# A change to a kernel

A Trainium2 kernel in raw Bass. Each change is traced through the code before it is run; then its result is given, and at the end why.

## The inputs

From the reference program:

~~~python
kernel_name = 'mk_pixart_seq_d4_seqx_r8_9d4382'
~~~

The reference program's inputs, by name, type and shape:

~~~text
x: float32 [16, 56, 128]
cond_1024: float32 [16, 128]
ctx_1024: float32 [16, 1500, 128]
L0_xcond_ln_gamma: float32 [128]
L0_xcond_ln_beta: float32 [128]
L0_xcond_Wq: float32 [128, 128]
L0_xcond_Wk: float32 [128, 128]
L0_xcond_Wv: float32 [128, 128]
L0_xcond_router_W: float32 [384, 3]
L0_xcond_router_b: float32 [3]
L0_xcond_e_w1: float32 [3, 384, 256]
L0_xcond_e_b1: float32 [3, 256]
L0_xcond_e_w2: float32 [3, 256, 128]
L0_xcond_e_b2: float32 [3, 128]
L0_xcond_gate_w1: float32 [384, 128]
L0_xcond_gate_b1: float32 [128]
L0_xcond_gate_w2: float32 [128, 128]
L0_xcond_gate_b2: float32 [128]
L0_xcond_out_w: float32 [128, 128]
L0_xcond_out_b: float32 [128]
L1_xcond_Wq: float32 [128, 128]
L1_xcond_bq: float32 [128]
L1_xcond_Wkv: float32 [128, 256]
L1_xcond_bkv: float32 [256]
L1_xcond_Wp: float32 [128, 128]
L1_xcond_bp: float32 [128]
L1_xcond_Wss_q: float32 [128, 256]
L1_xcond_bss_q: float32 [256]
L1_xcond_Wss_kv: float32 [128, 256]
L1_xcond_bss_kv: float32 [256]
L2_xcond_W_mod: float32 [128, 768]
L2_xcond_b_mod: float32 [768]
L2_xcond_W_qkv: float32 [128, 384]
L2_xcond_b_qkv: float32 [384]
L2_xcond_W_proj: float32 [128, 128]
L2_xcond_b_proj: float32 [128]
L2_xcond_W_qc: float32 [128, 128]
L2_xcond_b_qc: float32 [128]
L2_xcond_W_kvc: float32 [128, 256]
L2_xcond_b_kvc: float32 [256]
L2_xcond_W_cproj: float32 [128, 128]
L2_xcond_b_cproj: float32 [128]
L2_xcond_W_mlp1: float32 [128, 512]
L2_xcond_b_mlp1: float32 [512]
L2_xcond_W_mlp2: float32 [512, 128]
L2_xcond_b_mlp2: float32 [128]
L3_xcond_ln1_g: float32 [128]
L3_xcond_ln1_b: float32 [128]
L3_xcond_aff1_w: float32 [128, 256]
L3_xcond_aff1_b: float32 [256]
L3_xcond_ln2_g: float32 [128]
L3_xcond_ln2_b: float32 [128]
L3_xcond_aff2_w: float32 [128, 256]
L3_xcond_aff2_b: float32 [256]
L3_xcond_sa_qw: float32 [128, 128]
L3_xcond_sa_qb: float32 [128]
L3_xcond_sa_kw: float32 [128, 128]
L3_xcond_sa_kb: float32 [128]
L3_xcond_sa_vw: float32 [128, 128]
L3_xcond_sa_vb: float32 [128]
L3_xcond_sa_ow: float32 [128, 128]
L3_xcond_sa_ob: float32 [128]
L3_xcond_ca_qw: float32 [128, 128]
L3_xcond_ca_qb: float32 [128]
L3_xcond_ca_kw: float32 [128, 128]
L3_xcond_ca_kb: float32 [128]
L3_xcond_ca_vw: float32 [128, 128]
L3_xcond_ca_vb: float32 [128]
L3_xcond_ca_ow: float32 [128, 128]
L3_xcond_ca_ob: float32 [128]
L3_xcond_ffn_w1: float32 [128, 512]
L3_xcond_ffn_b1: float32 [512]
L3_xcond_ffn_w2: float32 [512, 128]
L3_xcond_ffn_b2: float32 [128]
~~~

## The kernel

This version passes the check below. Parts that the changes do not touch are left out, as marked.

~~~python
from contextlib import ExitStack
import concourse.bass as bass
from concourse import mybir
F32 = mybir.dt.float32
F16 = mybir.dt.float16
ALU = mybir.AluOpType
ACT = mybir.ActivationFunctionType
AX = mybir.AxisListType
B, T, D = 16, 56, 128
S = 1500
C = 12
KC = S // C
NT = 3
TC = C // NT
TK = S // NT
NH, DH = 16, 8
HG = 4
NG = NH // HG
GW = HG * T
PW = 2 * T
NP = NH // 2
R = B * T
HR = R // 2
# ... lines 24 to 30 stand in the diff
SC_RING = 3
MX_BANK, MX_RING = 3, 3
# ... lines 33 to 42 left out
MAXES = [2, 3, 2, 3, 2, 2, 3, 2, 3, 2, 0, 0]
SHIFT_SLOT = 11
# ... lines 45 to 53 stand in the diff
    "L1_xcond_Wq", "L1_xcond_Wkv", "L1_xcond_Wp", "L1_xcond_Wss_q", "L1_xcond_Wss_kv",
    "L2_xcond_W_mod", "L2_xcond_W_qkv", "L2_xcond_W_proj", "L2_xcond_W_qc", "L2_xcond_W_kvc", "L2_xcond_W_cproj",
# ... lines 56 to 74 left out
 GAMMA_1, BETA_1, GAMMA_2, BETA_2) = range(14)
NM = 14
def build(nc, x, cond, ctx, w, out, layers=4):
    with ExitStack() as stack:
        sems = {}
        def sem(name):
            if name not in sems:
                sems[name] = stack.enter_context(nc.semaphore(name))
            return sems[name]
        def sb(name, shape, dt=F32):
            return stack.enter_context(nc.sbuf_tensor(name, shape, dt))
        PS = stack.enter_context(nc.psum_tensor("PS", [128, 8, 512], F32))
# ... lines 87 to 107 left out
        half = sb("half", [128, 8])
        ident = sb("ident", [128, 128])
# ... lines 110 to 116 stand in the diff
        to_sums = sb("to_sums", [128, 2, D])
        parity = sb("parity", [PW, 2])
        pair_mask = sb("pair_mask", [PW, 2, D])
# ... lines 120 to 122 left out
        condT = sb("condT", [128, B])
        silu_t = sb("silu_t", [128, B])
# ... lines 125 to 131 stand in the diff
        cxT = sb("cxT", [128, S])
        v_sb = sb("v_sb", [KC, 2, C, NP, VW])
# ... lines 134 to 141 left out
        stats = sb("stats", [KC, C, 6])
        aggr = sb("aggr", [KC, C, 2])
        norm_b = sb("norm_b", [KC, 2, 2, C])
# ... lines 145 to 154 stand in the diff
        acc = sb("acc", [128, 2, 2, T])
# ... lines 156 to 165 stand in the diff
        sum0 = sb("sum0", [T, 2])
        rec0 = sb("rec0", [T, 2])
        km_b = q_parts[:, 0:2 * R].rearrange("p (a h t) -> p a h t", a=2, h=NH)
# ... lines 169 to 174 left out
        def ge(eng, name, value=1):
            if not (isinstance(value, int) and value <= 0):
                eng.wait_ge(sem(name), value)
# ... lines 178 to 197 left out
        def pipeline(eng, first, body):
            def at(b, i=None):
                return (b, b // 2, b % 2) if i is None else (2 * i + b, i + b // 2, b % 2)
            first()
            for b in range(2):
                body(*[at(b + k) for k in range(4)])
            with eng.Fori(1, B // 2 - 2) as i:
                for b in range(2):
                    body(*[at(b + k, i) for k in range(4)])
            for b in range(B - 4, B):
# ... lines 208 to 213 stand in the diff
        def rows_of(t, b):
            return t[:, bass.ds(b * T, T)]
# ... lines 216 to 237 left out
        CROSS_Q = {
# ... lines 239 to 242 left out
        SELF = {
# ... lines 244 to 256 left out
        def vector_loads(eng, names, signal):
            for name in names:
# ... lines 259 to 262 left out
                eng.dma_start(vrows[n:n + k, :], v.rearrange("(k p) -> k p", p=128)).then_inc(sem(signal), 16)
        @block.sync
        def _(sp):
            sp.dma_start(xrows[:, :, :], x.rearrange("b t d -> (b t) d").rearrange("(k p) d -> p k d", p=PW))\
              .then_inc(sem("x_loaded"), 16)
            sp.dma_start(cond_sb[:, :], cond).then_inc(sem("cond_loaded"), 16)
# ... lines 269 to 271 left out
            for layer in range(layers):
                n0 = B * (layer - 1)
                def load(batch):
                    b, i, p = batch
                    if layer == 1 and isinstance(b, int) and b < 2:
                        ge(sp, "ev_ready", B - 3 + b)
                        ge(sp, "bn_done", B - 3 + b)
                    else:
                        ge(sp, "cxT_ready", NT * (n0 + b - 1))
                    sp.dma_start(cx[:, p, :, :], ctx[bass.ds(b, 1)].rearrange("o (p c) d -> (o p) c d", p=KC))\
                      .then_inc(sem(f"cx_loaded{p}"), 16)
# ... lines 283 to 287 left out
                if layer == 0:
# ... lines 289 to 294 left out
                    for e in range(E):
                        sp.dma_start(w1[:, e, :, :], w["L0_xcond_e_w1"][e].rearrange("(k p) n -> p k n", p=128))\
                          .then_inc(sem("w_loaded"), 16)
                        sp.dma_start(w2[:, e, :, :], w["L0_xcond_e_w2"][e].rearrange("(k p) n -> p k n", p=128))\
                          .then_inc(sem("w_loaded"), 16)
                    with sp.Fori(1, B // 4) as i:
# ... lines 301 to 343 stand in the diff
                    q_for(batch, q_st, "q_loaded")
                def q_max(batch):
                    ge(sp, "max_ready", UNITS * (n0 + batch[0] - 1))
                    q_for(batch, q_mx, "q_mx_loaded")
                def first():
                    stack_q(0, "q_first")
                    q_max((0, 0, 0))
                    q_scores((0, 0, 0))
                    q_max((1, 0, 1))
# ... lines 353 to 366 stand in the diff
              .then_inc(sem("stored"), 16)
            sp.wait_ge(sem("stored"), 16)
        @block.gpsimd
        def _(pool):
            pool.memset(ident[:, :], 0.0).then_inc(sem("ident_zero"), 1)
# ... lines 372 to 378 left out
            pool.affine_select(out=ident[:, :], in_=ident[:, :], compare_op=ALU.not_equal, fill=1.0,
                               base=0, pattern=[[-1, 128]], channel_multiplier=1).then_inc(sem("ident_done"), 1)
# ... lines 381 to 393 stand in the diff
            with pool.Fori(1, B // 2) as i:
                for p in range(2):
# ... lines 396 to 414 left out
            def cross_copies(layer, rest):
                cr = cross_of(layer)
                n0 = B * cr["n"]
                def copies(batch):
                    b, i, p = batch
                    if cr["norm"] is not None:
                        ge(pool, "cx_normed", n0 + b - 1)
                        pool.tensor_copy(norm_b[:, p, 0, :], mean_all[:, bass.ds(b, 1), :].rearrange("p o c -> p (o c)"))\
                            .then_inc(sem("norm_copied"), 1)
                        pool.tensor_copy(norm_b[:, p, 1, :],
                                         rstd_all[:, cr["norm"], bass.ds(b, 1), :].rearrange("p o c -> p (o c)"))\
                            .then_inc(sem("norm_copied"), 1)
                    if cr["mod"]:
                        ge(pool, "cxT_done", NT * (b - 1))
                        pool.tensor_copy(mod_b[:, p, :], mod[:, KV_SCALE:KV_SHIFT + 1, bass.ds(b, 1)]
# ... lines 430 to 441 stand in the diff
                    last.then_inc(sem("cx_normed"), 1)
                if not rest:
# ... lines 444 to 451 left out
                def attend(batch, following, behind, third):
# ... lines 453 to 460 left out
            if layers > 1:
# ... lines 462 to 464 left out
                for p in range(2):
                    pool.memset(v_sb[:, p, :, :, 2 * DH:VW], 1.0).then_inc(sem("v_ones"), 1)
# ... lines 467 to 475 left out
        def _(act):
# ... lines 477 to 479 left out
            def norm_steps(k):
# ... lines 481 to 483 left out
                for u in range(2):
                    act.wait_ge(sem("ln_var"), 2 * k + u + 1)
                    act.activation(std8[:, u, :], PS[0:PW, 4 + u, 0:RT // 2], ACT.Sqrt,
                                   bias=eps[0:PW, LNS[k][1]:LNS[k][1] + 1]).then_inc(sem("ln_std"), 1)
# ... lines 488 to 494 left out
            def copy_ctx(batch, t):
                b, i, p, r = batch
                act.wait_ge(sem("cxT0_ready"), NT * b + t + 1)
                if t == 0:
                    ge(act, "s0_ready", b)
                act.activation(cxT[:, TK * t:TK * t + TK], PS[:, 6, 0:TK], ACT.Copy).then_inc(sem("cxT0_done"), 1)
# ... lines 501 to 512 left out
            def copy_evidence(batch):
                b, i, p, r = batch
                act.wait_ge(sem("evT_ready"), b + 1)
                act.activation(rows_of(A[6], b), PS[:, 3 * p, 0:T], ACT.Copy).then_inc(sem("evT_done"), 1)
# ... lines 517 to 533 left out
            def preparation(layer):
                cr = cross_of(layer)
                n0 = B * cr["n"]
                def misc(batch, k, bank=MISC_BANK):
# ... lines 538 to 540 left out
                    if kind == "T":
                        act.wait_ge(sem("cxT_ready"), NT * n + t + 1)
                        dst = cxT[:, TK * t:TK * t + TK]
                        if cr["mod"]:
                            if t == 0:
                                act.wait_ge(sem("mod_copied"), b + 1)
                            act.activation(dst, PS[:, bank, 0:TK], ACT.Identity, scale=mod_b[:, p, 0:1],
                                           bias=mod_b[:, p, 1:2]).then_inc(sem("cxT_done"), 1)
                        else:
# ... lines 550 to 556 stand in the diff
                        act.wait_ge(sem("v_ready"), NT * n + t + 1)
                        act.activation(v_sb[:, p, TC * t:TC * t + TC, :, 0:2 * DH],
                                       PS[0:KC, bank, :].rearrange("p (c r d) -> p c r d", c=TC, r=NP), ACT.Copy)\
# ... lines 560 to 585 left out
            def cross(layer):
                cr = cross_of(layer)
# ... lines 588 to 602 stand in the diff
                        n = C * (n0 + b) + c
                        if c == 0 and following:
                            misc(following, SLOT_MISC[0][1])
                        ge(act, "pv_done", n - (RING - 1))
                        for u in range(2):
                            act.wait_ge(sem("scores_ready"), 2 * n + u + 1)
                            act.activation(probs[:, c % RING, u * HR:(u + 1) * HR],
# ... lines 610 to 616 stand in the diff
                def exponentials(batch):
# ... lines 618 to 621 left out
                def back(batch):
# ... lines 623 to 626 left out
                    act.activation(pT_b, PS[0:PW, 4, 0:NP * T], ACT.Copy).then_inc(sem("spT_done"), 1)
# ... lines 628 to 655 left out
        def _(pe):
            mm = pe.matmul
            def linear(dst, weights, rows, signal):
# ... lines 659 to 661 left out
                last.then_inc(sem(signal), 1)
            def half_of(t):
                return lambda u: halves(t)[:, u, :]
            pe.wait_ge(sem("ident_done"), 1)
# ... lines 666 to 669 left out
            def norm_steps(k):
# ... lines 671 to 673 left out
                for u in range(2):
                    mm(pair(0)[:, u, :], mean_w[:, :], halves(X)[:, u, :], start=True, stop=True).then_inc(sem("ln_mean"), 1)
# ... lines 676 to 763 left out
            def preparation(layer):
                cr = cross_of(layer)
                n0 = B * cr["n"]
                def misc(batch, k, bank=MISC_BANK):
# ... lines 768 to 776 left out
                            pe.wait_ge(sem("k_lo_done"), NT * n + wt + 1)
                        else:
                            ge(pe, {"T": "cxT_done", "V": "v_done"}[was], NT * n + wt + 1)
                    if kind == "T":
                        if t == 0:
                            if cr["norm"] is None:
                                pe.wait_ge(sem(f"cx_loaded{p}"), 16 * (B // 2 * cr["n"] + i + 1))
# ... lines 784 to 789 left out
                    elif kind == "K":
                        pe.wait_ge(sem("cxT_done"), NT * n + t + 1)
                        mm(PS[:, bank, 0:TK], cr["kw"], cxT[:, TK * t:TK * t + TK], start=True, stop=True)\
                            .then_inc(sem("k_ready"), 1)
                    else:
                        pe.wait_ge(sem("cxT_done"), NT * n + t + 1)
# ... lines 796 to 799 left out
                        last.then_inc(sem("v_ready"), 1)
# ... lines 801 to 842 left out
            def cross(layer):
                cr = cross_of(layer)
                n0 = B * cr["n"]
                wq_, _, src, signal = CROSS_Q[layer]
# ... lines 847 to 849 left out
                    pe.wait_ge(sem("ln_done"), 8)
# ... lines 851 to 877 stand in the diff
                    b, i, p = batch
                    n = C * (n0 + b) + c
                    pe.wait_ge(sem("exp_done"), 2 * (n + 1))
                    if c % TC == 0:
                        pe.wait_ge(sem("v_done"), NT * (n0 + b) + c // TC + 1)
# ... lines 883 to 890 left out
                def join_pair(i, behind):
                    pe.wait_ge(sem("attn_read"), n0 + 2 * i + 2)
                    if behind:
                        pe.wait_ge(sem("k_hi_done"), NT * (n0 + behind[0]) + 2)
                        pe.wait_ge(sem("k_lo_done"), NT * (n0 + behind[0]) + 2)
# ... lines 896 to 900 left out
                def scores(batch, c):
                    b, i, p = batch
                    n = C * (n0 + b) + c
# ... lines 904 to 915 stand in the diff
                    shift((0, 0, 0))
                def attend(batch, following, behind, _):
# ... lines 918 to 922 left out
                    for c in range(C):
                        if c:
                            scores(batch, c)
                        elif before:
                            values(before, C - 2)
# ... lines 928 to 935 stand in the diff
                            of_next, k = SLOT_MISC[c]
                            if joins and k == 5:
                                pe.wait_ge(sem("attn_out"), PAIRS * cr["n"] + i)
                            if following if of_next else behind:
                                misc(following if of_next else behind, k)
# ... lines 941 to 947 stand in the diff
                        if following and c == SHIFT_SLOT:
                            shift(following)
# ... lines 950 to 955 left out
                linear(pair(0), [cr["ow"]], [half_of(A[5])], "co_ready")
# ... lines 957 to 963 stand in the diff
                def turn(batch):
# ... lines 965 to 985 left out
                def values(batch):
# ... lines 987 to 1001 left out
                def back(b):
                    turn(b)
# ... lines 1004 to 1014 stand in the diff
                linear(pair(0), [W[f[2]][:, k, :] for k in range(4)], [half_of(A[5 + k]) for k in range(4)], "ffn_ready")
# ... lines 1016 to 1036 left out
        def _(dve):
            chain = [0]
            def then(instruction):
                chain[0] += 1
                instruction.then_inc(sem("dve_chain"), 1)
                dve.wait_ge(sem("dve_chain"), chain[0])
            dve.wait_ge(sem("xT_ready"), 1)
            dve.tensor_copy(halves(X), pair(0)).then_inc(sem("x_in"), 1)
# ... lines 1045 to 1056 left out
            norm_steps(0)
            dve.wait_ge(sem("ident_done"), 1)
# ... lines 1059 to 1065 stand in the diff
                dve.tensor_copy(pair_mask[:, h // 2, :].rearrange("p (g m d) -> p g m d", g=NG, m=HG)[:, :, h, :],
                                parity[:, h % 2:h % 2 + 1].unsqueeze(2).to_broadcast([PW, NG, DH]))\
                   .then_inc(sem("dve_consts"), 1)
            tiles = ident[:, :].rearrange("p (j i) -> p j i", j=4)
# ... lines 1070 to 1073 left out
            dve.tensor_tensor(head_mask[:, :], head_mask[:, :], head_one[:, :], ALU.add).then_inc(sem("dve_consts"), 1)
# ... lines 1075 to 1104 left out
            def modulate(dst, scale, shift, signal, k):
                dve.wait_ge(sem("ln_done"), 2 * (k + 1))
                then(dve.tensor_tensor(by_batch(dst), by_batch(XH), spread(scale), ALU.mult))
                dve.tensor_tensor(by_batch(dst), by_batch(dst), spread(shift), ALU.add).then_inc(sem(signal), 1)
# ... lines 1109 to 1166 left out
            def preparation(layer):
                cr = cross_of(layer)
                n0 = B * cr["n"]
                def k_low(batch, k, bank=MISC_BANK):
                    kind, t = MISC[k]
                    if kind != "K":
                        return
# ... lines 1174 to 1180 stand in the diff
                       .then_inc(sem("k_lo_done"), 1)
# ... lines 1182 to 1207 left out
            for k in range(2 * E + 1):
# ... lines 1209 to 1214 left out
                dve.scalar_tensor_tensor(out=(OALL, A[3])[k % 2][:, :], in0=A[8][:, :], scalar=1.0, in1=A[7][:, :],
                                         op0=ALU.add, op1=ALU.mult).then_inc(sem("hid_done"), 1)
# ... lines 1217 to 1220 left out
                if k >= 2 and k % 2 == 0:
# ... lines 1222 to 1227 left out
                    else:
                        then(dve.tensor_tensor(A[9][:, :], A[9][:, :], A[e][:, :], ALU.mult))
                        dve.tensor_tensor(A[6][:, :], A[6][:, :], A[9][:, :], ALU.add).then_inc(sem("expert_done"), 1)
# ... lines 1231 to 1236 left out
            dve.scalar_tensor_tensor(out=X[:, :], in0=A[8][:, :], scalar=0.5, in1=X[:, :],
                                     op0=ALU.mult, op1=ALU.add).then_inc(sem("x0"), 1)
            dve.wait_ge(sem("x0"), 1)
            def cross(layer):
                cr = cross_of(layer)
                n0 = B * cr["n"]
                _, qb, _, _ = CROSS_Q[layer]
# ... lines 1244 to 1254 stand in the diff
                    last.then_inc(sem("q_split"), 1)
# ... lines 1256 to 1264 stand in the diff
                    n = n0 + b
                    def step(instruction, k):
                        instruction.then_inc(sem("split_chain"), 1)
                        dve.wait_ge(sem("split_chain"), 2 * n + k)
                    dve.wait_ge(sem("max_done"), UNITS * (n + 1))
                    step(dve.tensor_reduce(mneg[:, :], mx[:, :, :], AX.X, ALU.max), 1)
# ... lines 1271 to 1279 stand in the diff
                    dve.wait_ge(sem("pv_done"), C * (n + 1))
                    pv = PS[:, PV_BANK, 0:2 * PW].rearrange("p (k h t) -> p k h t", k=2, h=2)
# ... lines 1282 to 1284 left out
                    dve.scalar_tensor_tensor(out=acc[:, :, p, :], in0=pv[:, :, 1, :], scalar=head_mask[:, 1:2],
                                             in1=acc[:, :, p, :], op0=ALU.mult, op1=ALU.add).then_inc(sem("attn_read"), 1)
                def divide(i):
                    n = PAIRS * cr["n"] + i
                    dve.wait_ge(sem("pair_ready"), n + 1)
                    dve.reciprocal(orec[:, :], PS[:, MISC_BANK, PW:2 * PW]).then_inc(sem("orec_done"), 1)
# ... lines 1291 to 1297 left out
                def attend(batch, following, behind, _):
# ... lines 1299 to 1301 left out
                    for c in range(C):
                        if c == 0 and not start:
                            finish((b - 1, None, 1 - p))
                        tiles = list(range(u, u + MAXES[c])) if following else []
# ... lines 1306 to 1320 left out
                dve.wait_ge(sem("attn_out"), PAIRS * (cr["n"] + 1))
                dve.tensor_scalar(A[5][:, :], OALL[:, :], cr["vb"], None, ALU.add).then_inc(sem("attn_all"), 1)
                dve.wait_ge(sem("co_ready"), layer)
                done = {1: "x1", 2: "x2_cross", 3: "x3_cross"}[layer]
                dve.scalar_tensor_tensor(out=halves(X), in0=pair(0), scalar=cr["ob"], in1=halves(X),
                                         op0=ALU.add, op1=ALU.add).then_inc(sem(done), 1)
                dve.wait_ge(sem(done), 1)
            def self_attention(layer):
                s, _, bs, _, ob = SELF[layer]
# ... lines 1330 to 1333 left out
                dve.tensor_scalar(halves(A[6]), pair(3), bs[1], None, ALU.add).then_inc(sem("self_qkv"), 1)
                def front(batch):
# ... lines 1336 to 1344 left out
                    dve.tensor_reduce(mx_u, sc, AX.X, ALU.max).then_inc(sem("ss_max"), 1)
# ... lines 1346 to 1350 left out
                def back(batch):
# ... lines 1352 to 1356 left out
                    dve.tensor_tensor(rows_of(OALL, b), PS[:, 7, 0:T], orec[:, 0:T], ALU.mult).then_inc(sem("so_out"), 1)
                def both(b, n, beside):
                    front(n)
                    ahead(k_low, beside[0:1], SELF_BANK)
                    back(b)
# ... lines 1362 to 1368 stand in the diff
                    then(dve.tensor_tensor(by_batch(A[7]), by_batch(A[7]), spread(GATE_A), ALU.mult))
                    dve.tensor_tensor(X[:, :], X[:, :], A[7][:, :], ALU.add).then_inc(sem("x2_self"), 1)
                    dve.wait_ge(sem("x2_self"), 1)
                else:
                    dve.scalar_tensor_tensor(out=halves(X), in0=pair(0), scalar=ob, in1=halves(X),
                                             op0=ALU.add, op1=ALU.add).then_inc(sem("x3_self"), 1)
                    dve.wait_ge(sem("x3_self"), 1)
            def ffn(layer):
                f = FFN[layer]
                ge(dve, "ffn_ready", layer - 1)
                if layer == 2:
                    then(dve.tensor_scalar(halves(CEN), pair(0), col(f[3]), None, ALU.add))
                    then(dve.tensor_tensor(by_batch(CEN), by_batch(CEN), spread(GATE_M), ALU.mult))
                    dve.tensor_tensor(X[:, :], X[:, :], CEN[:, :], ALU.add).then_inc(sem("x2"), 1)
                else:
                    dve.scalar_tensor_tensor(out=halves(X), in0=pair(0), scalar=col(f[3]), in1=halves(X),
                                             op0=ALU.add, op1=ALU.add).then_inc(sem("x3"), 1)
                dve.wait_ge(sem(f"x{layer}"), 1)
            if layers > 1:
                norm_steps(1)
                modulate(A[4], Q_SCALE, Q_SHIFT, "L1_xq", 1)
# ... lines 1390 to 1409 stand in the diff
                dve.tensor_copy(xrows[:, 4 * k:4 * k + 4, :], PS[0:PW, 4 + k, :].rearrange("p (c d) -> p c d", c=4))\
                   .then_inc(sem("rows_out"), 1)
# ... lines 1412 to 1426 left out
~~~

## The check

Each version is built for the chip and then run in the instruction-level simulator with its race detector on. The run must end, and the outputs must be finite and agree with the reference within bounds. A version can fail by a data race, a semaphore race, a deadlock, NaN or inf, wrong values, a read of memory that it has not written, or a refusal by the build. The simulator fills memory that was never written with NaN and refuses most reads of bytes that still belong to an earlier tile. The race detector takes semaphore waits and drains, with what follows from them, as order. Queue order serves between TensorE's matmuls and transposes, except in the row-tile case below; on another engine it does not order a compute instruction's write after an earlier compute instruction's read, whatever the distance. It also counts as data races, when nothing orders them, two engines on one PSUM bank and 32-partition quadrant, reads included; two matmuls from different row tiles of one tiling mode into one bank and quadrant; and two Pool instructions in which different Q7 cores both read or both write the same 16 partitions, the cores being counted from each operand's start partition. A wait on an engine's compute instruction covers its earlier compute instructions. Most reads of SBUF or PSUM bytes last written under another tensor's name are refused, padding included.

## Change 1, to the kernel above

~~~diff
--- before.py
+++ after.py
@@ -24,7 +24,8 @@
 RT = R // PW
 E = 3
 DFF = 4 * D
-ROWS = 98
+QUAD = 4
+ROWS = 2 + 3 * 2 * DH
 VW = 2 * DH + 2
 RING = 4
 UNITS = NP * NT
@@ -45,9 +46,9 @@
 PAIR_SLOT = 6
 PAIRS = B // 2
 DVE_CONSTS = 2 + HG + 5
-PIECES = ((0, TK), (TK, S))
-PIECE_OF = (0, 1, 1)
-STACKED = 16 * 3 * NG
+PARTS = (0, 0, 1)
+Q_PART_OF = (0, 1, 0)
+STACKED = 16 * 2 * len(PARTS)
 WEIGHTS = [
     "L0_xcond_Wq", "L0_xcond_Wk", "L0_xcond_Wv", "L0_xcond_gate_w1", "L0_xcond_gate_w2", "L0_xcond_out_w",
     "L0_xcond_router_W",
@@ -110,7 +111,7 @@
         ident16 = sb("ident16", [128, 128], F16)
         mean_w = sb("mean_w", [128, 128])
         mask16 = sb("mask16", [128, NH])
-        mask = sb("mask", [128, HG])
+        mask = sb("mask", [128, 2])
         head_mask = sb("head_mask", [128, 2])
         head_one = sb("head_one", [128, 2])
         to_dims = sb("to_dims", [128, 2, D])
@@ -125,7 +126,8 @@
         siluT = sb("siluT", [128, B])
         mod = sb("mod", [128, NM, B])
         X = sb("X", [128, R])
-        A = [sb(f"A{i}", [128, R]) for i in range(10)]
+        A_first = sb("A_first", [128, 4, R])
+        A = [A_first[:, k, :] for k in range(4)] + [sb(f"A{i}", [128, R]) for i in range(4, 10)]
         CEN, SQ, XH = A[0], A[1], A[3]
         OALL = sb("OALL", [128, R])
         cx = sb("cx", [KC, 2, C, D])
@@ -145,10 +147,12 @@
         mod_b = sb("mod_b", [128, 2, 2])
         k_hi = sb("k_hi", [128, S], F16)
         k_lo = sb("k_lo", [128, S], F16)
-        k_st = sb("k_st", [128, 2, NG, S], F16)
-        q_all = sb("q_all", [96, NG, B, GW], F16)
-        q_st = sb("q_st", [128, 2, NG, GW], F16)
-        q_mx = sb("q_mx", [96, 2, NG, GW], F16)
+        k_st = sb("k_st", [128, 2, QUAD, S], F16)
+        q_all = sb("q_all", [128, QUAD, B, PW], F16)
+        q_st = sb("q_st", [128, 2, QUAD, PW], F16)
+        q_mx = sb("q_mx", [128, 2, QUAD, PW], F16)
+        k_dram = nc.dram_tensor("k_dram", [2, 128, S], F16).ap()
+        q_dram = nc.dram_tensor("q_dram", [2, 128, B, PW], F16).ap()
         mx = sb("mx", [PW, NP, NT])
         mneg = sb("mneg", [PW, NP])
         msplit = sb("msplit", [PW, NP, 2], F16)
@@ -156,10 +160,10 @@
         orec = sb("orec", [128, 2 * T])
         q_parts = sb("q_parts", [128, 4 * R])
         probs = q_parts[0:KC, 0:RING * R].rearrange("p (n r) -> p n r", n=RING)
-        qh_all = q_parts[:, 0:2 * R].bitcast(F16).rearrange("p (b h t) -> p b h t", b=B, h=HG)
-        ql_all = q_parts[:, 2 * R:4 * R].bitcast(F16).rearrange("p (b h t) -> p b h t", b=B, h=HG)
+        qh_all = q_parts[:, 0:R].bitcast(F16).rearrange("p (b h t) -> p b h t", b=B, h=2)
+        ql_all = q_parts[:, R:2 * R].bitcast(F16).rearrange("p (b h t) -> p b h t", b=B, h=2)
         qk_b = sb("qk_b", [128, 2, T])
-        p0 = k_st[0:T, :, :, :].rearrange("p a g s -> p a (g s)").bitcast(F32)[:, :, 0:S]
+        p0 = A_first[0:T, :, :].rearrange("p k r -> p (k r)")[:, 0:2 * S].rearrange("p (a s) -> p a s", a=2)
         pT0 = probs[0:KC, 0, 0:C * T]
         ev_rows = sb("ev_rows", [T, D])
         neg0 = sb("neg0", [T, 2])
@@ -208,6 +212,11 @@
                 body(*[at(b + k) if b + k < B else None for k in range(4)])
         def ge_ahead(eng, *waits):
             values = [(name, v if isinstance(v, int) else eng.snap(v)) for name, v in waits]
+            eng.wait_ge(sem("ident_done"), 1)
+            for name, v in values:
+                ge(eng, name, v)
+        def ge_known(eng, *waits):
+            values = [(name, v if isinstance(v, int) else eng.to_reg(v)) for name, v in waits]
             eng.wait_ge(sem("ident_done"), 1)
             for name, v in values:
                 ge(eng, name, v)
@@ -301,43 +310,52 @@
                         for r in range(4):
                             load0(4 * i + r, r)
                     continue
-                def stack(batch, piece):
+                def k_out(batch, t):
                     b, i, p = batch
                     n = n0 + b
-                    lo, hi = PIECES[piece]
-                    if piece == 0:
-                        sp.wait_ge(sem("k_ready"), NT * n + 2)
-                    elif isinstance(b, int) and b < 2:
-                        sp.wait_ge(sem("v_ready"), NT * n + 1)
-                    else:
-                        sp.wait_ge(sem("scores_ready"), 2 * C * (n - 1))
-                    for g in range(NG):
-                        for c, src in enumerate((k_hi, k_hi, k_lo)):
-                            sp.dma_start(k_st[32 * c:32 * c + 32, p, g, lo:hi], src[32 * g:32 * g + 32, lo:hi])\
-                              .then_inc(sem(f"k_stacked{piece}"), 16)
+                    ge_known(sp, (f"k_stacked{t}", STACKED * n), ("k_lo_done", NT * n + t + 1))
+                    for part, src in enumerate((k_hi, k_lo)):
+                        sp.dma_start(k_dram[part, :, TK * t:TK * t + TK], src[:, TK * t:TK * t + TK])\
+                          .then_inc(sem(f"k_out{t}"), 16)
+                def k_in(batch, t):
+                    b, i, p = batch
+                    n = n0 + b
+                    free = 0 if isinstance(b, int) and b < 2 else 2 * C * (n - 2) + 2 * TC * (t + 1)
+                    ge_known(sp, ("scores_ready", free), (f"k_out{t}", 32 * (n + 1)))
+                    for a in range(2):
+                        for k, part in enumerate(PARTS):
+                            r = 64 * a + 2 + 2 * DH * k
+                            sp.dma_start(k_st[r:r + 2 * DH, p, :, TK * t:TK * t + TK],
+                                         k_dram[part, 64 * a:64 * a + 64, TK * t:TK * t + TK]
+                                         .rearrange("(k d) s -> d k s", k=QUAD)).then_inc(sem(f"k_stacked{t}"), 16)
                 load((0, 0, 0))
                 load((1, 0, 1))
-                stack((0, 0, 0), 0)
-                load((2, 1, 0))
-                stack((0, 0, 0), 1)
-                stack((1, 0, 1), 0)
-                load((3, 1, 1))
-                stack((1, 0, 1), 1)
+                for b in range(2):
+                    for t in range(NT):
+                        k_out((b, 0, b), t)
+                    load((b + 2, 1, b))
+                    for t in range(NT):
+                        k_in((b, 0, b), t)
                 for p in range(2):
                     ge(sp, f"q_loaded{p}", 16 * (B // 2) * (layer - 1))
                     ge(sp, f"q_mx_loaded{p}", 16 * (B // 2) * (layer - 1))
                 def stack_q(k, signal):
                     lo, hi = Q_PARTS[k]
                     sp.wait_ge(sem("q_split"), 2 * (layer - 1) + k + 1)
-                    for g in range(NG):
-                        for c, src in enumerate((qh_all, ql_all, qh_all)):
-                            sp.dma_start(q_all[32 * c:32 * c + 32, g, lo:hi, :],
-                                         src[32 * g:32 * g + 32, lo:hi, :, :].rearrange("p b h t -> p b (h t)"))\
-                              .then_inc(sem(signal), 16)
-                    sp.wait_ge(sem(signal), 16 * 3 * NG * layer)
+                    for part, src in enumerate((qh_all, ql_all)):
+                        sp.dma_start(q_dram[part, :, lo:hi, :], src[:, lo:hi, :, :].rearrange("p b h t -> p b (h t)"))\
+                          .then_inc(sem("q_out"), 16)
+                    sp.wait_ge(sem("q_out"), 64 * (layer - 1) + 32 * (k + 1))
+                    for a in range(2):
+                        for j, part in enumerate(Q_PART_OF):
+                            r = 64 * a + 2 + 2 * DH * j
+                            sp.dma_start(q_all[r:r + 2 * DH, :, lo:hi, :].rearrange("p k b n -> p k (b n)"),
+                                         q_dram[part, 64 * a:64 * a + 64, lo:hi, :]
+                                         .rearrange("(k d) b n -> d k (b n)", k=QUAD)).then_inc(sem(signal), 16)
+                    sp.wait_ge(sem(signal), STACKED * layer)
                 def q_for(batch, dst, name):
                     b, i, p = batch
-                    sp.dma_start(dst[0:96, p, :, :], q_all[:, :, bass.ds(b, 1), :].rearrange("p g o n -> p g (o n)"))\
+                    sp.dma_start(dst[0:64 + ROWS, p, :, :], q_all[0:64 + ROWS, :, bass.ds(b, 1), :].rearrange("p k o n -> p k (o n)"))\
                       .then_inc(sem(f"{name}{p}"), 16)
                 def q_scores(batch):
                     ge(sp, "scores_ready", 2 * C * (n0 + batch[0] - 1))
@@ -353,14 +371,20 @@
                     stack_q(1, "q_stacked")
                 def attend(batch, following, behind, third):
                     b, i, p = batch
+                    start = isinstance(b, int) and b == 0
                     if following:
+                        if not start:
+                            k_in(following, 2)
                         q_scores(following)
                     if behind:
-                        q_max(behind)
-                        stack(behind, 0)
                         if not (isinstance(b, int) and b + 4 >= B):
                             load((b + 4, i + 2, p))
-                        stack(behind, 1)
+                        k_out(behind, 0)
+                        k_out(behind, 1)
+                        k_in(behind, 0)
+                        k_out(behind, 2)
+                        k_in(behind, 1)
+                        q_max(behind)
                 pipeline(sp, first, attend)
             sp.wait_ge(sem("rows_out"), 2)
             sp.dma_start(out.rearrange("b t d -> (b t) d").rearrange("(k p) d -> p k d", p=PW), xrows[:, :, :])\
@@ -381,13 +405,14 @@
             vector_loads(pool, VECTORS[1::2], "vec_loaded_pool")
             pool.wait_ge(sem("ident_done"), 1)
             pool.wait_ge(sem("consts"), 6)
-            pool.memset(k_st[96:128, :, :, :], 1.0).then_inc(sem("k_ones"), 1)
+            for a in range(2):
+                pool.memset(k_st[64 * a:64 * a + 2, :, :, :], 1.0).then_inc(sem("k_ones"), 1)
+            pool.memset(q_all[:, :, :, :], 0.0).then_inc(sem("k_ones"), 1)
             def qk_copy(batch):
                 b, i, p = batch
                 if not (isinstance(b, int) and b < 2):
                     pool.wait_ge(sem("s0_ready"), b - 1)
                 pool.tensor_copy(qk_b[:, p, :], rows_of(A[5], b)).then_inc(sem("qk_copied"), 1)
-            pool.wait_ge(sem("k_ones"), 1)
             pool.wait_ge(sem("qk_done"), 1)
             qk_copy((0, 0, 0))
             qk_copy((1, 0, 1))
@@ -430,12 +455,8 @@
                                          .rearrange("p k o -> p (k o)")).then_inc(sem("mod_copied"), 1)
                 def normalise(batch):
                     b, i, p = batch
-                    loaded, copied = 16 * (B // 2 * (layer - 1) + i + 1), 2 * (n0 + b + 1)
-                    if not isinstance(b, int):
-                        loaded, copied = pool.to_reg(loaded), pool.to_reg(copied)
-                    pool.wait_ge(sem("ident_done"), 1)
-                    pool.wait_ge(sem(f"cx_loaded{p}"), loaded)
-                    pool.wait_ge(sem("norm_copied"), copied)
+                    ge_known(pool, (f"cx_loaded{p}", 16 * (B // 2 * (layer - 1) + i + 1)),
+                             ("norm_copied", 2 * (n0 + b + 1)))
                     for c in range(C):
                         last = pool.tensor_scalar(cx[:, p, c, :], cx[:, p, c, :], norm_b[:, p, 0, c:c + 1],
                                                   norm_b[:, p, 1, c:c + 1], ALU.subtract, ALU.mult)
@@ -550,7 +571,7 @@
                             act.activation(dst, PS[:, bank, 0:TK], ACT.Copy).then_inc(sem("cxT_done"), 1)
                     elif kind == "K":
                         act.wait_ge(sem("k_ready"), NT * n + t + 1)
-                        ge(act, f"k_stacked{PIECE_OF[t]}", STACKED * n)
+                        ge(act, f"k_out{t}", 32 * n)
                         act.activation(k_hi[:, TK * t:TK * t + TK], PS[:, bank, 0:TK], ACT.Identity, bias=cr["kb"])\
                            .then_inc(sem("k_hi_done"), 1)
                     else:
@@ -588,15 +609,19 @@
                 n0 = B * cr["n"]
                 misc = preparation(layer)
                 act.wait_ge(sem("cq_done"), layer)
-                ge(act, "q_first", 16 * 3 * NG * (layer - 1))
-                ge(act, "q_stacked", 16 * 3 * NG * (layer - 1))
+                ge(act, "q_out", 64 * (layer - 1))
                 ge(act, "dve_consts", DVE_CONSTS)
                 for lo, hi in Q_PARTS:
-                    for h in range(HG):
+                    for h in range(2):
                         act.activation(qh_all[:, lo:hi, h, :], by_batch(A[7])[:, lo:hi, :], ACT.Copy, scale=mask[:, h:h + 1])\
                            .then_inc(sem("q_high"), 1)
-                act.wait_ge(sem("q_first"), 16 * 3 * NG * layer)
-                act.wait_ge(sem("q_stacked"), 16 * 3 * NG * layer)
+                act.wait_ge(sem("q_out"), 64 * layer)
+                def shift_rows(batch):
+                    b, i, p = batch
+                    act.wait_ge(sem(f"q_loaded{p}"), 16 * (B // 2 * cr["n"] + i + 1))
+                    act.wait_ge(sem("shift_ready"), n0 + b + 1)
+                    act.activation(q_st[64:66, p, :, :], PS[64:66, MX_BANK, 0:QUAD * PW].rearrange("p (k n) -> p k n", k=QUAD),
+                                   ACT.Copy).then_inc(sem("shift_done1"), 1)
                 def attend(batch, following, behind, _):
                     b, i, p = batch
                     for c in range(C):
@@ -610,7 +635,9 @@
                                            PS[0:KC, (2 * c + u) % SC_RING, 0:HR], ACT.Exp).then_inc(sem("exp_done"), 1)
                         if c and c in SLOT_MISC and behind:
                             misc(behind, SLOT_MISC[c][1])
-                pipeline(act, lambda: None, attend)
+                        if following and c == SHIFT_SLOT:
+                            shift_rows(following)
+                pipeline(act, lambda: shift_rows((0, 0, 0)), attend)
             def self_attention(layer):
                 s = SELF[layer][0]
                 misc = preparation(layer)
@@ -851,27 +878,30 @@
                 linear(pair(2), [wq_], [half_of(src)], "cq_ready")
                 pe.wait_ge(sem("cq_done"), layer)
                 ge(pe, "dve_consts", DVE_CONSTS)
-                pe.wait_ge(sem("k_ones"), 1)
+                pe.wait_ge(sem("k_ones"), 3)
                 pe.wait_ge(sem("v_ones"), 2)
                 misc = preparation(layer)
                 def unit(batch, u):
                     b, i, p = batch
                     n = n0 + b
-                    t, rb = u // NP, u % NP
+                    t, a, k = u // NP, u % 2, u % NP // 2
                     if u == 0:
                         pe.wait_ge(sem(f"q_mx_loaded{p}"), 16 * (B // 2 * cr["n"] + i + 1))
                         ge(pe, "shift_done", n)
-                    if rb == 0:
-                        pe.wait_ge(sem(f"k_stacked{PIECE_OF[t]}"), STACKED * (n + 1))
+                        ge(pe, "shift_done1", n)
+                    if u % NP == 0:
+                        pe.wait_ge(sem(f"k_stacked{t}"), STACKED * (n + 1))
                     ge(pe, "max_done", UNITS * n + u + 1 - MX_RING)
-                    mm(PS[0:PW, MX_BANK + u % MX_RING, 0:TK], q_mx[0:96, p, rb // 2, (rb % 2) * PW:(rb % 2) * PW + PW],
-                       k_st[0:96, p, rb // 2, TK * t:TK * t + TK], start=True, stop=True).then_inc(sem("max_ready"), 1)
+                    mm(PS[0:PW, MX_BANK + u % MX_RING, 0:TK], q_mx[64 * a:64 * a + ROWS, p, k, :],
+                       k_st[64 * a:64 * a + ROWS, p, k, TK * t:TK * t + TK], start=True, stop=True)\
+                        .then_inc(sem("max_ready"), 1)
                 def shift(batch):
                     b, i, p = batch
                     pe.wait_ge(sem("split_done"), n0 + b + 1)
                     pe.wait_ge(sem("max_done"), UNITS * (n0 + b + 1))
-                    for rb in range(NP):
-                        last = mm(PS[96:ROWS, MX_BANK + rb // 4, (rb % 4) * PW:(rb % 4) * PW + PW], msplit[:, rb, :],
+                    for r in range(NP):
+                        a, k = r // QUAD, r % QUAD
+                        last = mm(PS[64 * a:64 * a + 2, MX_BANK, k * PW:k * PW + PW], msplit[:, r, :],
                                   ident16[0:PW, 0:PW], start=True, stop=True, skip_group_check=True)
                     last.then_inc(sem("shift_ready"), 1)
                 def values(batch, c):
@@ -904,12 +934,15 @@
                     if c == 0:
                         pe.wait_ge(sem(f"q_loaded{p}"), 16 * (B // 2 * cr["n"] + i + 1))
                         pe.wait_ge(sem("shift_done"), n0 + b + 1)
-                    for u in range(2):
-                        ge(pe, "exp_done", 2 * n + u + 1 - SC_RING)
-                        for g in range(2 * u, 2 * u + 2):
-                            last = mm(PS[0:KC, (2 * c + u) % SC_RING, (g % 2) * GW:(g % 2) * GW + GW],
-                                      k_st[0:ROWS, p, g, c * KC:(c + 1) * KC], q_st[0:ROWS, p, g, :], start=True, stop=True)
-                        last.then_inc(sem("scores_ready"), 1)
+                        pe.wait_ge(sem("shift_done1"), n0 + b + 1)
+                    ge(pe, "exp_done", 2 * n + 2 - SC_RING)
+                    for k in range(QUAD):
+                        for a in range(2):
+                            last = mm(PS[0:KC, (2 * c + a) % SC_RING, k * PW:k * PW + PW],
+                                      k_st[64 * a:64 * a + ROWS, p, k, c * KC:(c + 1) * KC],
+                                      q_st[64 * a:64 * a + ROWS, p, k, :], start=True, stop=True)
+                            if k == QUAD - 1:
+                                last.then_inc(sem("scores_ready"), 1)
                 def first():
                     for u in range(UNITS):
                         unit((0, 0, 0), u)
@@ -928,8 +961,8 @@
                             values(before, C - 1)
                         tiles = list(range(u, u + MAXES[c])) if following else []
                         u += MAXES[c]
-                        if tiles:
-                            unit(following, tiles.pop(0))
+                        for t in tiles[:2]:
+                            unit(following, t)
                         if joins and c == PAIR_SLOT:
                             join_pair(i - 1, behind)
                         if c in SLOT_MISC:
@@ -941,7 +974,7 @@
                         if c and c % 2 == 0:
                             values(batch, c - 2)
                             values(batch, c - 1)
-                        for t in tiles:
+                        for t in tiles[2:]:
                             unit(following, t)
                         if c == 0:
                             scores(batch, c)
@@ -957,7 +990,7 @@
             def self_attention(layer):
                 s, wts, _, ow, _ = SELF[layer]
                 misc = preparation(layer)
-                pe.wait_ge(sem(f"L{layer}_xn"), 1)
+                pe.wait_ge(sem("self_xn"), s + 1)
                 for k in range(2):
                     linear(pair(2 + k), [wts[k]], [half_of(A[4])], "self_lin")
                 pe.wait_ge(sem("self_qkv"), s + 1)
@@ -1004,11 +1037,11 @@
                     ge(pe, "so_out", B * s + b[0])
                     values(b)
                 batches(pe, front, both, back)
-                pe.wait_ge(sem(f"so_all{layer}"), 1)
+                pe.wait_ge(sem("so_all"), s + 1)
                 linear(pair(0), [ow], [half_of(A[5])], "so_ready")
             def ffn(layer):
                 f = FFN[layer]
-                pe.wait_ge(sem(f"L{layer}_fn"), 1)
+                pe.wait_ge(sem("ffn_xn"), layer - 1)
                 for k in range(DFF // D):
                     linear(pair(k), [W[f[0]][:, 0, k * D:(k + 1) * D]], [half_of(A[4])], "ffn_hid_ready")
                 ge(pe, "ffn_hid_done", 4 * (layer - 1))
@@ -1059,7 +1092,7 @@
             dve.tensor_copy(ident16[:, :], ident[:, :]).then_inc(sem("dve_consts"), 1)
             dve.tensor_reduce(mask16[:, :], ident[:, :].rearrange("p (h d) -> p h d", h=NH), AX.X, ALU.add)\
                .then_inc(sem("dve_consts"), 1)
-            then(dve.tensor_reduce(mask[:, :], ident[:, :].rearrange("p (g h d) -> p h g d", g=NG, h=HG), AX.XY, ALU.add))
+            then(dve.tensor_reduce(mask[:, :], ident[:, :].rearrange("p (g h d) -> p h g d", g=NP, h=2), AX.XY, ALU.add))
             dve.wait_ge(sem("consts"), 6)
             then(dve.tensor_reduce(parity[:, :], ident[0:PW, 0:PW].rearrange("p (j k) -> p j k", j=2), AX.X, ALU.add))
             for h in range(HG):
@@ -1174,7 +1207,7 @@
                     b, i, p = batch
                     n = n0 + b
                     dve.wait_ge(sem("k_hi_done"), NT * n + t + 1)
-                    ge(dve, f"k_stacked{PIECE_OF[t]}", STACKED * n)
+                    ge(dve, f"k_out{t}", 32 * n)
                     cols = slice(TK * t, TK * t + TK)
                     dve.scalar_tensor_tensor(out=k_lo[:, cols], in0=PS[:, bank, 0:TK], scalar=cr["kb"],
                                              in1=k_hi[:, cols], op0=ALU.add, op1=ALU.subtract)\
@@ -1244,11 +1277,10 @@
                 dve.wait_ge(sem("cq_ready"), layer)
                 dve.tensor_scalar(halves(A[7]), pair(2), qb, QSCALE, ALU.add, ALU.mult).then_inc(sem("cq_done"), 1)
                 dve.wait_ge(sem("cq_done"), layer)
-                ge(dve, "q_first", 16 * 3 * NG * (layer - 1))
-                ge(dve, "q_stacked", 16 * 3 * NG * (layer - 1))
+                ge(dve, "q_out", 64 * (layer - 1))
                 for k, (lo, hi) in enumerate(Q_PARTS):
-                    for h in range(HG):
-                        dve.wait_ge(sem("q_high"), HG * (2 * (layer - 1) + k) + h + 1)
+                    for h in range(2):
+                        dve.wait_ge(sem("q_high"), 2 * (2 * (layer - 1) + k) + h + 1)
                         last = dve.scalar_tensor_tensor(out=ql_all[:, lo:hi, h, :], in0=by_batch(A[7])[:, lo:hi, :],
                                                         scalar=mask[:, h:h + 1], in1=qh_all[:, lo:hi, h, :],
                                                         op0=ALU.mult, op1=ALU.subtract)
@@ -1256,9 +1288,9 @@
                 k_low = preparation(layer)
                 def unit(batch, u):
                     b, i, p = batch
-                    t, rb = u // NP, u % NP
+                    t, r = u // NP, QUAD * (u % 2) + u % NP // 2
                     dve.wait_ge(sem("max_ready"), UNITS * (n0 + b) + u + 1)
-                    dve.tensor_reduce(mx[:, rb, t:t + 1], PS[0:PW, MX_BANK + u % MX_RING, 0:TK], AX.X, ALU.max)\
+                    dve.tensor_reduce(mx[:, r, t:t + 1], PS[0:PW, MX_BANK + u % MX_RING, 0:TK], AX.X, ALU.max)\
                        .then_inc(sem("max_done"), 1)
                 def shift(batch):
                     b, i, p = batch
@@ -1271,9 +1303,10 @@
                     step(dve.tensor_scalar(msplit[:, :, 0], mneg[:, :], -1.0, None, ALU.mult), 2)
                     dve.scalar_tensor_tensor(out=msplit[:, :, 1], in0=mneg[:, :], scalar=-1.0, in1=msplit[:, :, 0],
                                              op0=ALU.mult, op1=ALU.subtract).then_inc(sem("split_done"), 1)
+                    dve.wait_ge(sem(f"q_loaded{p}"), 16 * (B // 2 * cr["n"] + i + 1))
                     dve.wait_ge(sem("shift_ready"), n + 1)
-                    dve.tensor_copy(q_st[96:ROWS, p, :, :].rearrange("p (u g) n -> p u (g n)", u=2),
-                                    PS[96:ROWS, MX_BANK:MX_BANK + 2, 0:HR]).then_inc(sem("shift_done"), 1)
+                    dve.tensor_copy(q_st[0:2, p, :, :].rearrange("p k n -> p (k n)"), PS[0:2, MX_BANK, 0:QUAD * PW])\
+                       .then_inc(sem("shift_done"), 1)
                 def finish(batch):
                     b, i, p = batch
                     n = n0 + b
@@ -1362,7 +1395,7 @@
                     ahead(k_low, beside[1:3], SELF_BANK)
                 batches(dve, front, both, back)
                 dve.wait_ge(sem("so_out"), B * (s + 1))
-                dve.tensor_scalar(A[5][:, :], OALL[:, :], bs[2], None, ALU.add).then_inc(sem(f"so_all{layer}"), 1)
+                dve.tensor_scalar(A[5][:, :], OALL[:, :], bs[2], None, ALU.add).then_inc(sem("so_all"), 1)
                 dve.wait_ge(sem("so_ready"), s + 1)
                 if layer == 2:
                     then(dve.tensor_scalar(halves(A[7]), pair(0), ob, None, ALU.add))
@@ -1390,20 +1423,20 @@
                 cross(1)
             if layers > 2:
                 norm_steps(2)
-                modulate(A[4], SCALE_A, SHIFT_A, "L2_xn", 2)
+                modulate(A[4], SCALE_A, SHIFT_A, "self_xn", 2)
                 self_attention(2)
                 norm_steps(3)
                 cross(2)
                 norm_steps(4)
-                modulate(A[4], SCALE_M, SHIFT_M, "L2_fn", 4)
+                modulate(A[4], SCALE_M, SHIFT_M, "ffn_xn", 4)
                 ffn(2)
             if layers > 3:
                 norm_steps(5)
-                modulate(A[4], GAMMA_1, BETA_1, "L3_xn", 5)
+                modulate(A[4], GAMMA_1, BETA_1, "self_xn", 5)
                 self_attention(3)
                 cross(3)
                 norm_steps(6)
-                modulate(A[4], GAMMA_2, BETA_2, "L3_fn", 6)
+                modulate(A[4], GAMMA_2, BETA_2, "ffn_xn", 6)
                 ffn(3)
             dve.wait_ge(sem("rows_ready"), 1)
             for k in range(2):
~~~

### Trace

1. Hunks in order.
- Constants: `QUAD=4`, `ROWS=2+3*16=50`, `PARTS=(0,0,1)`, `Q_PART_OF=(0,1,0)`, `STACKED=16*2*3=96`.
- `mask` becomes [128,2]. `A[0..3]` become slices of `A_first`.
- `k_st` [128,2,4,1500], `q_all` [128,4,16,112], `q_st`/`q_mx` [128,2,4,112]; new `k_dram`, `q_dram`.
- `qh_all`/`ql_all` shrink to two heads; `p0` moves from `k_st` to `A_first`.
- `ge_known` added.
- SP: `stack` replaced by `k_out`/`k_in` (semaphores `k_out{t}`, `k_stacked{t}`); `stack_q` goes through `q_dram` (`q_out`); `q_for` copies 114 partitions; `attend` reordered.
- Pool: three memsets on `k_ones`; `pool.wait_ge(sem("k_ones"), 1)` removed; `normalise` uses `ge_known`.
- ACT: waits on `k_out{t}`, `q_out`; new `shift_rows` (`shift_done1`).
- PE: `unit`, `shift`, `scores` use 50 rows from partition `64*a`; two units issued back to back; semaphores renamed.
- DVE: mask, `k_out`, `q_out`, `mx` index, shift copy to rows 0:2, renames.

2. Space. `q_all` falls from 4·16·224·2 = 28672 to 14336 bytes; `q_st` and `q_mx` halve; `k_st` stays 24000 bytes. The total shrinks.

3. Are the DMA operands legal? `r = 64*a + 2 + 16*k` gives 2, 18, 34, 66, 82, 98, each 16 partitions, ending at 50 and 114. The partition comes from dim 0 of the SBUF side; `"(k d) s -> d k s"` is applied on the DRAM side only. Destination [16,4,500] matches source [16,4,500]. F16 to F16, so no cast on the SP queue.

4. Key semaphores. `k_in` issues 2·3 DMAs, 96 = `STACKED` per (batch, t); `k_out` issues 2, 32.
- `k_out(n,t)` waits `k_stacked{t} >= 96n`: all reads of that `k_dram` slice by batch n−1 are complete. It waits `k_lo_done >= 3n+t+1`, and DVE waited `k_hi_done` for the same count, so both sources are written.
- `k_in(n,t)` waits `k_out{t} >= 32(n+1)`. `k_out(n+1,t)` needs `96(n+1)`, so no later batch's increments can fill either count.
- `k_hi`/`k_lo` rewrite: `ge(act, f"k_out{t}", 32 * n)` and the DVE twin close the write after read.
- `free`: batch n−2 shares slot p; slice t covers chunks 4t..4t+3 (125·4 = 500), whose scores end at 24(n−2)+8(t+1). For n=2: 8, 16, 24. That equals the formula. The two increments per chunk sit on the last two matmuls, and matmuls complete in program order (the Trainium skill, "TensorE: Matmul & The Clock Gate").
- Coverage: `first` stacks batches 0 and 1; `attend(0)` skips `k_in(1,2)`; `attend(b)` gives `k_in(b+1,2)`, `k_in(b+2,0)`, `k_in(b+2,1)`. At b=14 `k_in(15,2)` is the last. Each is issued once.

5. Deadlock? In `attend(b)`, `k_in(b+1,2)` needs scores of b−1 complete and `k_out(b+1,2)` from the previous trip; PE needs it at unit 16, chunk 6 by `MAXES` (2,5,7,10,12,14,17). `k_in(behind,1)` needs chunk 7 of b. PE's unit 0 of the next trip needs `q_max(behind)`, issued last, after waits that all lie in trip b. The `MISC` and `SLOT_MISC` tables are left out, so the slot of each K step is not traced. No cycle shows in the printed lines.

6. Query semaphores. `q_out` gains 32 per part, 64 per layer, matching `64*(layer-1)+32*(k+1)`. `signal` gains 2·3·16 = 96 per layer. SP waits for each `signal` before going on, so `q_dram` reads finish before the next layer's writes. `probs` aliases `q_parts`; `act.wait_ge(sem("q_out"), 64 * layer)` precedes the exponentials.

7. Matmuls from two row tiles. In `scores`, a=0 and a=1 write banks `(2c)%3` and `(2c+1)%3`. Chunk 0: banks 0, 1. Chunk 1: banks 2, 0, so row tile 64 writes bank 0, which row tile 0 wrote. Is it ordered? `ge(pe, "exp_done", 2*n+2-3)` at n=1 is 1: the exp of (0,0), which waited `scores_ready >= 1`, the last bank-0 matmul. Bank 2 of chunk 2 (banks 1, 2... `4%3=1`, `5%3=2`) needs exp (1,0), count 3 = 2·2−1. Closed. In `unit`, bank `3+u%3` changes row tile every reuse, and `max_done >= 24n+u-2` is the reduce of unit u−3, which waited for that matmul. `shift` waits for all 24.

8. Shift copies. DVE reads `PS[0:2, MX_BANK]`, ACT reads `PS[64:66, MX_BANK]`: quadrants 0 and 2 of bank 3, which the Trainium skill, "PSUM — Partial Sum Buffer", reports as free of collision. Both wait `shift_ready` and `q_loaded{p}`, since the DMA now also writes rows 0:2 and 64:66. Unit 0 waits for both `shift_done` counts before rewriting bank 3. Index check: unit `a=u%2, k=u%8//2`, DVE `r=4a+k`, shift `a,k=r//4,r%4`; pair r holds dims 64a+16k, in the old column order of `probs`.

9. First reads. `q_for` reads `q_all[0:114]`; rows 0:2 and 50:66 come only from the memset. `k_st` rows 0:2, 64:66 come from the memsets, the rest from `k_in`. Is SP's `stack_q` write ordered after the memset? SP waits `q_split`, which follows `cq_ready`, which follows layer 0, which needs `qk_copied` from later Pool instructions. Under the check a wait on an engine's compute instruction covers its earlier compute instructions, so that is ordered.

10. The memsets' Pool neighbours, with the `k_ones` wait removed.
- `k_st[0:2]` then `k_st[64:66]`: each counted from its start partition, core 0 in both, but partitions 0–15 and 64–79 differ; no shared group.
- `k_st[64:66]` then `pool.memset(q_all[:, :, :, :], 0.0)`: the first starts at partition 64, so counted from its start core 0 writes group 64–79. The second starts at 0, so core 4 writes group 64–79. Both write.
- Between them stands no wait and no drain; each only increments `k_ones`. The Trainium skill, "GPSIMD Engine Reference", warns that consecutive Pool instructions are no barrier between Q7 cores.
- The removed `pool.wait_ge(sem("k_ones"), 1)` was the line that separated the offset memset `k_st[96:128]` from `qk_copy`, a 128-partition write to a different tensor, `qk_b`. The check's rule counts partitions and names no tensor, so it binds across tensors. `qk_copy` now also writes group 64–79 from core 4, behind only `qk_done`, which nothing printed orders after the memset.
This meets the check's definition of a data race on every schedule.

11. Remaining places. Renames: `self_xn` waits `s+1`, `ffn_xn` waits `layer-1` (1, 2), `so_all` `s+1`; `so_ready` uses the same `s+1`. `p0` in `A_first` overlaps `A[0..3]` (3000 of 3584 columns); its layer-0 users are left out, and `A[e]` is read in the expert stage, so that overlap is not traced.

12. Weighing. The counts and PSUM orderings close. The Pool pair of step 10 has no ordering line, occurs in the set-up before any layer's attention, and is independent of timing. The `p0` overlap is a later, unverified risk. The forecast is a data race between the `k_st[64:66]` memset and the `q_all` memset.

Verdict before the run: it fails with a data race (chance of passing: 10 in 100).

### Result

The version failed with a data race.

~~~text
RaceCondition: Serialization hazard (Pool instruction with Q7 core 0 writing SBUF partitions 64-79 then Pool instruction with Q7 core 4 writing SBUF partitions 64-79): the earlier instruction is Pool instruction #33 and engine Pool is only synchronized with Pool instructions through #13 when the current instruction issues; two Q7 cores both reading, or both writing, the same 16 SBUF partitions at the same time can corrupt data and hang the Pool engine (seen on trn2 hardware). Make the Pool engine wait for the earlier instruction's completion before it issues the current one.
Earlier instruction:
I-1702 :  PL Memset out=[dt.float16@k_st_set+768000:[[12000, 2], [1, 12000]]] mode=Const constant=15360  update:S[k_ones]++1
Current instruction:
I-1703 :  PL Memset out=[dt.float16@q_all_set:[[7168, 128], [1, 7168]]] mode=Const constant=0  update:S[k_ones]++1
~~~

## Trying a fix

Step 10 already found this fault: the earlier Memset starts at partition 64 of `k_st`, so Q7 core 0 writes 64-79, while the `q_all` Memset lets core 4 write them. Pool, synchronized only through #13, must wait for #33. `k_ones` at 2 supplies that before the third memset, and `qk_copy` inherits it.

~~~diff
--- before.py
+++ after.py
@@ -408,4 +408,5 @@
             for a in range(2):
                 pool.memset(k_st[64 * a:64 * a + 2, :, :, :], 1.0).then_inc(sem("k_ones"), 1)
+            pool.wait_ge(sem("k_ones"), 2)
             pool.memset(q_all[:, :, :, :], 0.0).then_inc(sem("k_ones"), 1)
             def qk_copy(batch):
~~~

Both `k_st` memsets finish before Pool issues the `q_all` memset. That memset and `qk_copy` both start at partition 0, so their cores match. The third increment comes after the new wait, and PE still waits for 3; no cycle arises because both counted memsets precede the wait. No space is added. The remaining risk is a fault hidden behind this early one, chiefly the layer-0 users of `p0` in `A_first`, which are left out. Chance of passing: 77 in 100.

The patched version passed the check.

The run confirms that `pool.wait_ge(sem("k_ones"), 2)` cures the reported pair, and no second fault showed; the patched version was not run on a chip. The count must be 2, since the first increment belongs to the `k_st[0:2]` memset. It gives up the overlap of the `q_all` memset, and of the Pool instructions after it, with the two `k_st` memsets. The printed Pool lines show no other pair that breaks this rule. The forecast's doubt about `p0` rested on left-out lines.

## Why change 1 failed

The rule is the check's: two Pool instructions in which different Q7 cores both read or both write the same 16 partitions need an order, cores being counted from each operand's start partition, whichever tensors are touched. Here both write. Before the change, the removed self-wait on `k_ones` protected the one offset memset in the printed lines. The message says that this overlap can corrupt data and hang the Pool engine, as seen on trn2. No chip run is shown.

The trace in hindsight. Step 10 decided it. Two details are false. Step 4 says that `first` stacks batches 0 and 1, but the printed loop `for b in range(2):` that stands before SP's `def first()` does; the coverage drawn from it still holds. Step 1 says that PE's `shift` uses 50 rows from partition `64*a`; only `unit` and `scores` do. `shift` reads `msplit[:, r, :]` over `PW` = 112 rows and writes two rows at `64*a`. Nothing in the forecast rests on that.

Step 10's second pair, the offset memset and `qk_copy`, was not reported, as the run stopped at the earlier one. The patched version's wait stands before both `q_all` and `qk_copy`, so it orders that pair too; the `q_all` memset and `qk_copy` start at the same partition and need no wait for this rule. A version that orders only the first pair was not run.

Steps 5 and 11 rested on left-out lines (`MISC`, `SLOT_MISC`, the users of `p0`), step 9 on the unprinted link from `qk_copied` to `cq_ready`. The patched version leaves that code unchanged and passes, which settles those doubts for the simulator only.

To carry over. When a change adds or reorders Pool instructions or drops a Pool self-wait, count for each unordered pair the Q7 core per 16-partition group from each operand's start partition, reads against reads and writes against writes, also across different tensors. A write starting at partition 64 next to a 128-partition write needs an order between them, such as a wait on the earlier one's completion semaphore.
